# Two gated cross-attention and feed-forward layers over a 77-row context

A Trainium2 kernel in raw Bass, and a series of changes to it. Each change is traced through the code, then its result is given.

The kernel runs `BATCH` = 2 passes, and in each pass every compute queue walks the same stage list `PLAN`, while the sync queue moves rows and context. The 1024 rows are held in `x` as two halves A and B of 512 rows, so that the feed-forward stages of one half run beside the attention stages of the other. Weights and activations are split into a high and a low F32R part, and three products per term accumulate in PSUM banks named `side`, `up`, `att_acc` and `ffn_acc`. Order between queues comes from counted semaphores: `Signal.at(i, *key)` is `i * len(self.keys)` plus the place of the key plus one. Loads and stores count 16 per transfer on their own semaphores, such as `x_in`, `ctx_in` and `x_stored`.

## The inputs

The reference program's inputs, by name, type and shape:

~~~text
x: float32 [2, 1024, 256]
ctx_1024: float32 [2, 77, 256]
mask_BxS2_bk0: bool [2, 77]
mask_1xSxS2_ff0: float32 [1, 1024, 77]
g_xattn: float32 [2]
g_ffn: float32 [2]
L0_xattn_rms_scale: float32 [256]
L0_xattn_q_w: float32 [4, 256, 64]
L0_xattn_kv_w: float32 [2, 1, 256, 64]
L0_xattn_out_w: float32 [4, 64, 256]
L0_ffn_w1: float32 [256, 1024]
L0_ffn_b1: float32 [1024]
L0_ffn_w2: float32 [1024, 256]
L0_ffn_b2: float32 [256]
L1_xattn_kernel_q: float32 [1, 1, 256, 256]
L1_xattn_kernel_k: float32 [1, 1, 256, 256]
L1_xattn_kernel_v: float32 [1, 1, 256, 256]
L1_xattn_bias_q: float32 [256]
L1_xattn_bias_k: float32 [256]
L1_xattn_bias_v: float32 [256]
L1_ffn_wi_w: float32 [1024, 256]
L1_ffn_wo_w: float32 [256, 1024]
L1_ffn_lora_As: float32 [8, 16, 256]
L1_ffn_lora_Bs: float32 [8, 1024, 16]
L1_ffn_top_k_indices: int32 [2]
L1_ffn_top_k_values: float32 [2]
~~~

## The kernel

This version passes the check below. Parts that the changes do not touch are left out, as marked.

~~~python
from contextlib import ExitStack
import numpy as np
import concourse.bass as bass
from concourse import mybir
F32 = mybir.dt.float32
F32R = mybir.dt.float32r
BF16 = mybir.dt.bfloat16
I32 = mybir.dt.int32
U8 = mybir.dt.uint8
ALU = mybir.AluOpType
ACT = mybir.ActivationFunctionType
AX_X = mybir.AxisListType.X
P = 128
BATCH, SEQ, D = 2, 1024, 256
CTX = 77
HEADS, HEAD = 4, 64
PAIR = 2 * CTX
LOGITS = HEADS * CTX
PCH = -(-LOGITS // 3)
PPAD = 3 * PCH
FF = 1024
FCH = FF // P
DCH = D // P
GROUP = 512
TILES = GROUP // P
A, B = 0, 1
EXPERTS, RANK = 8, 16
LORA = 3 * 2 * RANK
RING = 3
MASK_FILL = -2.3819763e+38
LN_EPS, RMS_EPS = 1e-5, 1e-6
C_ID, C_RMS, C_B1, C_GATE, C_BQ, C_BK, C_V, C_LANE = 0, 128, 130, 138, 142, 144, 146, 148
C_B2 = C_LANE + LORA
C_BV = C_B2 + D
C_FILL = C_BV + D
C_END = C_FILL + 2
PREP = {"wq0": 5, "bk16": 8, "gb2": 9, "pick": 16, "wq1": 18, "la": 20, "lb0": 24, "lbd": 28}
def attention0(g):
    return [[("norm", 0, g)], [("lnT", 0, g)], [("q", g)], [("qT", g)], [("lg", g)], [("soft", g)],
            [("pT", g)], [("pv", g)], [("res0", g), ("norm", 1, g)], [("lnT", 1, g)]]
def attention1(g):
    return [[("norm", 2, g)], [("lnT", 2, g)], [("qp", g)], [("sc", g)], [("out", g)], [("res1", g)],
            [("norm", 3, g)], [("lnT", 3, g)], [("u", g)], []]
def ffn0(g):
    steps = []
    for s in range(FCH + 2):
        step = []
        if s < FCH:
            step += [("up0", g, s)]
        if s >= 2:
            step += [("down", 0, g, s - 2)]
        steps.append(step)
    return steps
def ffn1(g):
    steps = []
    for s in range(FCH + 2):
        step = []
        if s < FCH:
            step += [("base1", g, s)]
        if 1 <= s <= FCH:
            step += [("delta1", g, s - 1)]
        if s >= 2:
            step += [("down", 1, g, s - 2)]
        steps.append(step)
    return steps
def beside(main, other):
    out = []
    for m, o in zip(main, other):
        out += m + o
    return out
def flat(steps):
    return [s for step in steps for s in step]
def plan():
    a0 = attention0(A)
    ctx = {0: [("kv",)], 1: [("kvT",)], 3: [("vo",)], 5: [("kp",)], 6: [("vp",)]}
    order = []
    for n, step in enumerate(a0):
        order += step + ctx.get(n, [])
    order += beside(ffn0(A), attention0(B)) + [("resf", 0, A)]
    order += beside(ffn0(B), attention1(A)) + [("resf", 0, B)]
    order += beside(ffn1(A), attention1(B)) + [("resf", 1, A)]
    order += flat(ffn1(B)) + [("resf", 1, B)]
    return order
PLAN = plan()
TILES_OF = {
# ... lines 86 to 99 left out
SIDE = [t for s in PLAN if s[0] in TILES_OF for t in TILES_OF[s[0]](*s[1:])]
assert len(SIDE) % 2 == 0
CHUNKS = [(l, g, c) for l in range(2) for g in (A, B) for c in range(FCH)]
class Signal:
    def __init__(self, sem, keys):
        self.sem, self.keys = sem, list(keys)
        self.number = {k: n for n, k in enumerate(self.keys)}
    def at(self, i, *key):
        return i * len(self.keys) + (self.number[key] + 1)
def gated_flamingo(nc, t_in, x_out):
    with ExitStack() as ctx:
        def sb(name, shape, dt=F32):
            return ctx.enter_context(nc.sbuf_tensor(name, shape, dt))
        def sem(name):
            return ctx.enter_context(nc.semaphore(name))
        def signal(name, keys):
            return Signal(sem(name), keys)
        small = sb("small", [P, C_END])
        rope_q = sb("rope_q", [P, SEQ // P, 2, HEAD])
        rope_k = sb("rope_k", [CTX, 2, 2 * HEAD])
        stage = sb("stage", [P, 2, FF])
        wq0_h, wq0_l = sb("wq0_h", [P, DCH, D], F32R), sb("wq0_l", [P, DCH, D], F32R)
        wq1_h, wq1_l = sb("wq1_h", [P, DCH, D], F32R), sb("wq1_l", [P, DCH, D], F32R)
# ... lines 123 to 162 left out
        def pT_h(g, k):
            return T_h[g][0:PCH, k, :] if k < DCH else T3_h[0:PCH, :]
        def pT_l(g, k):
            return T_l[g][0:PCH, k, :] if k < DCH else T3_l[0:PCH, :]
        q_h, q_l = sb("q_h", [P, 2, GROUP], F32R), sb("q_l", [P, 2, GROUP], F32R)
        probs = sb("probs", [P, TILES, PPAD])
        wide = sb("wide", [P, 2, GROUP])
        st, mv = sb("st", [P, TILES, 6]), sb("mv", [P, TILES, 2])
        var, rstd = sb("var", [P, TILES]), sb("rstd", [P, TILES])
        peak = sb("peak", [P, TILES, HEADS])
        total, inv = sb("total", [P, TILES, HEADS]), sb("inv", [P, TILES, HEADS])
        u3 = [sb(f"u3_{g}", [LORA, GROUP], F32R) for g in (A, B)]
        hid = sb("hid", [P, RING, GROUP])
        hid_h, hid_l = sb("hid_h", [P, RING, GROUP], F32R), sb("hid_l", [P, RING, GROUP], F32R)
        r0 = sb("r0", [P, 2, GROUP])
        flat1 = probs[:, :, :].rearrange("p t s -> p (t s)")[:, 0:2 * GROUP]
        wq0_stage = wide[:, 0, :].rearrange("p (c n) -> p c n", c=DCH)
        wq1_stage = wide[:, 1, :].rearrange("p (c n) -> p c n", c=DCH)
        lora_b = r0[:, :, :].rearrange("p h n -> p (h n)")
        lora_a = hid[:, 0, 0:D]
        side = [ctx.enter_context(nc.psum_tensor(f"side{i}", [P, 512], F32)) for i in range(2)]
        up = [ctx.enter_context(nc.psum_tensor(f"up{i}", [P, 512], F32)) for i in range(2)]
        att_acc = [ctx.enter_context(nc.psum_tensor(f"att_acc{i}", [P, 512], F32)) for i in range(2)]
        ffn_acc = [ctx.enter_context(nc.psum_tensor(f"ffn_acc{i}", [P, 512], F32)) for i in range(2)]
        in_small, in_rope, in_wq0, in_wq1, in_ctxw = sem("in_small"), sem("in_rope"), sem("in_wq0"), sem("in_wq1"), sem("in_ctxw")
        in_outw, in_lora, in_mask1 = sem("in_outw"), sem("in_lora"), sem("in_mask1")
        in_piece = [sem("in_piece0"), sem("in_piece1")]
        piece_hi, piece_lo = sem("piece_hi"), sem("piece_lo")
        prep_dve, prep_act, prep_pool, prep_pe = sem("prep_dve"), sem("prep_act"), sem("prep_pool"), sem("prep_pe")
        GS = (A, B)
        ctx_in, x_in, x_stored = sem("ctx_in"), [sem("x_inA"), sem("x_inB")], [sem("x_stA"), sem("x_stB")]
        def stages(kind):
            return [s for s in PLAN if s[0] == kind]
        norms = [(l, g) for _, l, g in stages("norm")]
        lnT = [(l, g, c) for l, g in norms for c in range(DCH)]
        order_g = {k: [s[1] for s in stages(k)] for k in ("q", "qT", "lg", "soft", "pT", "pv", "res0", "qp", "sc", "out", "res1", "u")}
        side_full = signal("side_full", SIDE)
        acc_full = signal("acc_full", [(s[0], s[1], b) for s in PLAN if s[0] in ("pv", "out") for b in range(2)])
        up_full = signal("up_full", [k for k in CHUNKS])
        delta_full = signal("delta_full", [k for k in CHUNKS if k[0] == 1])
        down_full = signal("down_full", [k for k in CHUNKS])
        xT_hi, xT_lo = signal("xT_hi", lnT), signal("xT_lo", lnT)
        stats, moments, var_ok = signal("stats", norms), signal("moments", norms), signal("var_ok", norms)
        rstd_ok, xn_ok = signal("rstd_ok", norms), signal("xn_ok", norms)
        rot = signal("rot", [(g, h) for g in order_g["q"] for h in range(2)])
        rot_sum = signal("rot_sum", rot.keys)
        qT_hi, qT_lo = signal("qT_hi", rot.keys), signal("qT_lo", rot.keys)
        lg_max = signal("lg_max", [(g, t) for g in order_g["lg"] for t in range(TILES)])
        lg_sub = signal("lg_sub", lg_max.keys)
        exp_ok, sum_ok, inv_ok, prob_ok = (signal(n, [(g,) for g in order_g["soft"]]) for n in ("exp_ok", "sum_ok", "inv_ok", "prob_ok"))
        pT_hi = signal("pT_hi", [(g, k) for g in order_g["pT"] for k in range(3)])
        pT_lo = signal("pT_lo", pT_hi.keys)
        x_att0 = signal("x_att0", [(g, b) for g in order_g["res0"] for b in range(2)])
        x_bias = signal("x_bias", [(g,) for l, g in norms if l == 1])
        qp_ok = signal("qp_ok", [(g, c) for g in order_g["qp"] for c in range(DCH)])
        qp_hi, qp_lo = signal("qp_hi", qp_ok.keys), signal("qp_lo", qp_ok.keys)
        sc_ok, sc_hi, sc_lo = (signal(n, [(g,) for g in order_g["sc"]]) for n in ("sc_ok", "sc_hi", "sc_lo"))
        out_ok = signal("out_ok", [(g, b) for g in order_g["res1"] for b in range(2)])
        x_att1 = signal("x_att1", out_ok.keys)
        u_hi, u_lo = signal("u_hi", [(g,) for g in order_g["u"]]), signal("u_lo", [(g,) for g in order_g["u"]])
        act_ok = signal("act_ok", CHUNKS)
# ... lines 224 to 226 left out
        hid_hi1 = signal("hid_hi1", [k for k in CHUNKS if k[0] == 1])
        hid_lo = signal("hid_lo", CHUNKS)
        x_ffn = signal("x_ffn", [(l, g, b) for l in range(2) for g in GS for b in range(2)])
        c_step = signal("c_step", [(n,) for n in ("stats", "moments", "square", "eps", "mask", "kv", "cos", "sin", "rot")])
        c_rms_ok = signal("c_rms_ok", [()])
        kvT_hi, kvT_lo = signal("kvT_hi", [()]), signal("kvT_lo", [()])
        vo_hi, vo_lo = signal("vo_hi", [(0,), (1,)]), signal("vo_lo", [(0,), (1,)])
        kp_ok, kp_hi, kp_lo = signal("kp_ok", [()]), signal("kp_hi", [()]), signal("kp_lo", [()])
        vp_sum, vp_ok, vp_hi, vp_lo = (signal(n, [()]) for n in ("vp_sum", "vp_ok", "vp_hi", "vp_lo"))
        def freed(tile):
            kind, key = tile[0], tile[1:]
            return {"lnT": (xT_lo, key), "q": (rot, key), "qT": (qT_lo, key), "lg": (lg_sub, key), "pT": (pT_lo, key),
                    "qp": (qp_ok, key), "sc": (sc_ok, key), "u": (u_lo, key), "kv": (c_step, ("kv",)),
                    "kvT": (kvT_lo, ()), "vo": (vo_lo, key), "kp": (kp_ok, ()), "vp": (vp_sum, ())}[kind]
        side_of = {tile: side[n % 2] for n, tile in enumerate(SIDE)}
        slot = {k: n % RING for n, k in enumerate(CHUNKS)}
        before = {k: CHUNKS[n - RING] for n, k in enumerate(CHUNKS) if n >= RING}
        PIECES = [(w_h, w_l, a) for w_h, w_l in ((w1_h, w1_l), (w2_h, w2_l), (wi_h, wi_l), (wo_h, wo_l)) for a in range(2)]
        def half_of(w, a):
            return w[:, a, :] if w.shape[1] == DCH else w[:, a * (FCH // 2):(a + 1) * (FCH // 2), :].rearrange("p c n -> p (c n)")
        block = ctx.enter_context(nc.Block())
        @block.sync
        def _(sp):
            sp.dma_start(small[:, :], t_in["small"]).then_inc(in_small, 16)
            with sp.Fori(0, BATCH) as i:
                sp.wait_ge(x_stored[A], i * 16)
                sp.dma_start(x[:, A, :, :], t_in["x"][bass.ds(i, 1), A, :, :, :].rearrange("o t p d -> p (o t) d")).then_inc(x_in[A], 16)
                sp.wait_ge(vp_sum.sem, i)
                sp.dma_start(ctx_rows[:, :], t_in["ctx"][bass.ds(i, 1), :, :].rearrange("o s d -> (o s) d")).then_inc(ctx_in, 16)
                sp.dma_start(ctx_T[:, :, :], t_in["ctx_T"][bass.ds(i, 1), :, :, :].rearrange("o p c s -> p (o c) s")).then_inc(ctx_in, 16)
                sp.dma_start(mask0[:, :], t_in["mask0"][bass.ds(i, 1), :, :].rearrange("o a s -> (o a) s")).then_inc(ctx_in, 16)
                sp.wait_ge(x_ffn.sem, x_ffn.at(i, 1, A, 1))
                sp.dma_start(x_out[bass.ds(i, 1), A, :, :, :].rearrange("o t p d -> p (o t) d"), x[:, A, :, :]).then_inc(x_stored[A], 16)
            sp.wait_ge(x_stored[A], 16 * BATCH)
            sp.wait_ge(x_stored[B], 16 * BATCH)
        @block.gpsimd
        def _(pool):
            nc.gpsimd.memset(minus_half[:, :], -0.5).then_inc(prep_pool, 1)
            nc.gpsimd.memset(ones3[:, :], 1.0).then_inc(prep_pool, 1)
            nc.gpsimd.memset(kb_h[:, :].bitcast(F32), 0.0).then_inc(prep_pool, 1)
            nc.gpsimd.memset(kb_l[:, :].bitcast(F32), 0.0).then_inc(prep_pool, 1)
            nc.gpsimd.memset(v_pad[:, :, :], 0.0).then_inc(prep_pool, 1)
            nc.gpsimd.memset(probs[:, :, LOGITS:PPAD], 0.0).then_inc(prep_pool, 1)
            pool.wait_ge(prep_pool, 6)
            with pool.Fori(0, BATCH) as i:
                for stage_ in PLAN:
                    kind, key = stage_[0], stage_[1:]
                    if kind == "norm":
                        l, g = key
                        pool.wait_ge(var_ok.sem, var_ok.at(i, l, g))
                        nc.gpsimd.tensor_tensor(rstd[:, :], var[:, :], minus_half[:, :], ALU.pow).then_inc(rstd_ok.sem, 1)
                        if l == 1:
                            pool.wait_ge(xn_ok.sem, xn_ok.at(i, l, g))
                            pool.wait_ge(prep_dve, PREP["gb2"])
                            nc.gpsimd.tensor_tensor(x[:, g, :, :], x[:, g, :, :],
                                                    gb2[:, :].unsqueeze(1).broadcast_to([P, TILES, D]), ALU.add).then_inc(x_bias.sem, 1)
                    elif kind == "kv":
                        pool.wait_ge(c_step.sem, c_step.at(i, "eps"))
                        nc.gpsimd.tensor_tensor(c_rms[:, :], c_sq[:, 1:2], minus_half[0:CTX, 0:1], ALU.pow).then_inc(c_rms_ok.sem, 1)
                    elif kind == "q":
                        g, = key
                        for h in range(2):
                            pool.wait_ge(rot.sem, rot.at(i, g, h))
                            nc.gpsimd.tensor_tensor(xn[:, 2 * h:2 * h + 2, :].rearrange("p t d -> p (t d)"),
                                                    flat1[:, h * 512:(h + 1) * 512], wide[:, h, :], ALU.add).then_inc(rot_sum.sem, 1)
                    elif kind == "qp":
                        g, = key
                        for c in range(DCH):
                            pool.wait_ge(qp_hi.sem, qp_hi.at(i, g, c))
                            nc.gpsimd.tensor_tensor(q_l[:, c, :], flat1[:, c * 512:(c + 1) * 512], q_h[:, c, :].bitcast(F32),
                                                    ALU.subtract).then_inc(qp_lo.sem, 1)
                    elif kind == "res1":
                        g, = key
                        for b in range(2):
                            pool.wait_ge(out_ok.sem, out_ok.at(i, g, b))
                            rows = x[:, g, 2 * b:2 * b + 2, :].rearrange("p t d -> p (t d)")
                            nc.gpsimd.tensor_tensor(rows, rows, wide[:, b, :], ALU.add).then_inc(x_att1.sem, 1)
                    elif kind == "up0" or kind == "delta1":
                        l, (g, c) = int(kind == "delta1"), key
                        s = slot[l, g, c]
                        hi = hid_hi1 if l else hid_hi0
                        pool.wait_ge(hi.sem, hi.at(i, l, g, c))
                        nc.gpsimd.tensor_tensor(hid_l[:, s, :], hid[:, s, :], hid_h[:, s, :].bitcast(F32), ALU.subtract).then_inc(hid_lo.sem, 1)
        @block.scalar
        def _(act):
            act.dma_start(wq0_stage[:, :, :], t_in["wq0"]).then_inc(in_wq0, 16)
            act.dma_start(rope_q[:, :, :, :], t_in["rope_q"]).then_inc(in_rope, 16)
            act.dma_start(rope_k[:, :, :], t_in["rope_k"]).then_inc(in_rope, 16)
            act.dma_start(wkv0[:, :, :], t_in["wkv0"]).then_inc(in_ctxw, 16)
            act.dma_start(wk1[:, :, :], t_in["wk1"]).then_inc(in_ctxw, 16)
            act.dma_start(wv1[:, :, :], t_in["wv1"]).then_inc(in_ctxw, 16)
            act.dma_start(out_w[:, :, :], t_in["out_w"]).then_inc(in_outw, 16)
            act.dma_start(lora_a[:, :], t_in["lora_a"]).then_inc(in_lora, 16)
            act.dma_start(lora_b, t_in["lora_b"]).then_inc(in_lora, 16)
            act.dma_start(topk[:, :], t_in["topk"]).then_inc(in_lora, 16)
            act.dma_start(wq1_stage[:, :, :], t_in["wq1"]).then_inc(in_wq1, 16)
            act.dma_start(mask1[:, :], t_in["mask1"]).then_inc(in_mask1, 16)
            for n in range(2):
                act.dma_start(stage[:, n, :], t_in["pieces"][n]).then_inc(in_piece[n], 16)
            act.wait_ge(in_small, 16)
            nc.scalar.activation(gate[:, :], small[:, C_GATE:C_GATE + 4], ACT.Tanh).then_inc(prep_act, 1)
            for n, (w_h, w_l, a) in enumerate(PIECES):
                act.wait_ge(in_piece[n % 2], 16 * (n // 2 + 1))
                nc.scalar.activation(half_of(w_h, a), stage[:, n % 2, :], ACT.Copy).then_inc(piece_hi, 1)
                if n + 2 < len(PIECES):
                    act.wait_ge(piece_lo, n + 1)
                    act.dma_start(stage[:, n % 2, :], t_in["pieces"][n + 2]).then_inc(in_piece[n % 2], 16)
            with act.Fori(0, BATCH) as i:
                act.wait_ge(x_stored[B], i * 16)
                act.dma_start(x[:, B, :, :], t_in["x"][bass.ds(i, 1), B, :, :, :].rearrange("o t p d -> p (o t) d")).then_inc(x_in[B], 16)
                for stage_ in PLAN:
                    kind, key = stage_[0], stage_[1:]
                    if kind == "lnT":
                        l, g = key
                        for c in range(DCH):
                            act.wait_ge(side_full.sem, side_full.at(i, "lnT", l, g, c))
                            nc.scalar.activation(T_h[g][:, c, :], side_of["lnT", l, g, c][:, :], ACT.Copy).then_inc(xT_hi.sem, 1)
                    elif kind == "qT":
                        g, = key
                        for p in range(2):
                            act.wait_ge(side_full.sem, side_full.at(i, "qT", g, p))
                            nc.scalar.activation(q_h[:, p, :], side_of["qT", g, p][:, :], ACT.Copy).then_inc(qT_hi.sem, 1)
                    elif kind == "soft":
                        g, = key
                        act.wait_ge(lg_sub.sem, lg_sub.at(i, g, TILES - 1))
                        nc.scalar.activation(probs[:, :, 0:LOGITS], probs[:, :, 0:LOGITS], ACT.Exp).then_inc(exp_ok.sem, 1)
                    elif kind == "pT":
                        g, = key
                        for k in range(3):
                            act.wait_ge(side_full.sem, side_full.at(i, "pT", g, k))
                            nc.scalar.activation(pT_h(g, k), side_of["pT", g, k][0:PCH, :], ACT.Copy).then_inc(pT_hi.sem, 1)
                    elif kind == "kvT":
                        act.wait_ge(side_full.sem, side_full.at(i, "kvT"))
# ... lines 360 to 385 left out
                    elif kind == "qp":
                        g, = key
                        for c in range(DCH):
                            act.wait_ge(side_full.sem, side_full.at(i, "qp", g, c))
                            nc.scalar.activation(flat1[:, c * 512:(c + 1) * 512], side_of["qp", g, c][:, :], ACT.Relu,
                                                 bias=small[:, C_BQ + c:C_BQ + c + 1]).then_inc(qp_ok.sem, 1)
                            act.wait_ge(qp_ok.sem, qp_ok.at(i, g, c))
                            nc.scalar.activation(q_h[:, c, :], flat1[:, c * 512:(c + 1) * 512], ACT.Copy).then_inc(qp_hi.sem, 1)
# ... lines 394 to 401 left out
                    elif kind == "up0":
# ... lines 403 to 405 left out
                        if (0, g, c) in before:
                            act.wait_ge(hid_lo.sem, hid_lo.at(i, *before[0, g, c]))
                        nc.scalar.activation(hid[:, s, :], up[c % 2][:, :], ACT.Gelu, bias=small[:, C_B1 + c:C_B1 + c + 1]).then_inc(act_ok.sem, 1)
                    elif kind == "base1":
                        g, c = key
# ... lines 411 to 415 left out
                    elif kind == "delta1":
# ... lines 417 to 420 left out
                        nc.scalar.activation(hid_h[:, s, :], hid[:, s, :], ACT.Copy).then_inc(hid_hi1.sem, 1)
                act.wait_ge(x_ffn.sem, x_ffn.at(i, 1, B, 1))
                act.dma_start(x_out[bass.ds(i, 1), B, :, :, :].rearrange("o t p d -> p (o t) d"), x[:, B, :, :]).then_inc(x_stored[B], 16)
        @block.vector
        def _(dve):
            did = [0]
            def prep(ins, name=None):
                did[0] += 1
                ins.then_inc(prep_dve, 1)
                if name:
                    assert PREP[name] == did[0], (name, did[0])
                dve.wait_ge(prep_dve, did[0])
            v = nc.vector
            dve.wait_ge(in_small, 16)
            prep(v.tensor_scalar(rms1[:, :], small[:, C_RMS:C_RMS + DCH], 1.0, None, ALU.add))
            dve.wait_ge(in_wq0, 16)
            for c in range(DCH):
# ... lines 438 to 441 left out
            for c in range(DCH):
                prep(v.tensor_scalar(wkv0[:, c, :], wkv0[:, c, :], rms1[:, c:c + 1], None, ALU.mult))
            prep(v.tensor_scalar(bk16[:, :], small[:, C_BK:C_BK + DCH], 1.0 / D ** 0.5, None, ALU.mult), "bk16")
            dve.wait_ge(prep_act, 1)
            prep(v.tensor_scalar(gb2[:, :], small[:, C_B2:C_B2 + D], gate[:, 2:3], None, ALU.mult), "gb2")
            dve.wait_ge(in_lora, 48)
            prep(v.tensor_scalar(topk16[:, :], topk[:, :], float(RANK), None, ALU.mult))
            lane = small[:, C_LANE:C_LANE + LORA].rearrange("p (b k r) -> p b k r", b=3, k=2)
            hot = [pick[:, n, :].rearrange("p (b k r) -> p b k r", b=3, k=2) for n in range(3)]
            prep(v.memset(pick[:, :, :], 0.0))
# ... lines 452 to 467 left out
                    prep(v.tensor_copy(lb[:, cols], bank2[h][0:LORA, :]))
                    low = slice(2 * LORA // 3, LORA)
                    prep(v.tensor_tensor(lb[low, cols], bank2[h][low, :], lb[low, cols].bitcast(F32), ALU.subtract),
                         ("lb0", "lbd")[n] if h else None)
            for n, (w_h, w_l, a) in enumerate(PIECES):
                dve.wait_ge(piece_hi, n + 1)
                v.tensor_tensor(half_of(w_l, a), stage[:, n % 2, :], half_of(w_h, a).bitcast(F32), ALU.subtract).then_inc(piece_lo, 1)
            with dve.Fori(0, BATCH) as i:
                for stage_ in PLAN:
                    kind, key = stage_[0], stage_[1:]
                    if kind == "norm":
                        l, g = key
                        if l == 0:
                            dve.wait_ge(x_in[g], i * 16 + 16)
                        elif l == 1:
                            dve.wait_ge(x_att0.sem, x_att0.at(i, g, 1))
                        elif l == 2:
                            dve.wait_ge(x_ffn.sem, x_ffn.at(i, 0, g, 1))
                        else:
                            dve.wait_ge(x_att1.sem, x_att1.at(i, g, 1))
                        for t in range(TILES):
                            last = v.bn_stats(st[:, t, :], x[:, g, t, :])
                        last.then_inc(stats.sem, 1)
                        dve.drain()
                        for t in range(TILES):
                            last = v.bn_aggr(mv[:, t, :], st[:, t, :])
                        last.then_inc(moments.sem, 1)
                        dve.wait_ge(moments.sem, moments.at(i, l, g))
                        if l == 0:
                            v.tensor_scalar(var[:, :], mv[:, :, 1], 1.0 + RMS_EPS, RMS_EPS * LN_EPS, ALU.mult, ALU.add).then_inc(var_ok.sem, 1)
                        else:
                            v.tensor_scalar(var[:, :], mv[:, :, 1], LN_EPS, None, ALU.add).then_inc(var_ok.sem, 1)
                        dve.wait_ge(rstd_ok.sem, rstd_ok.at(i, l, g))
                        for t in range(TILES):
                            last = v.tensor_scalar(xn[:, t, :], x[:, g, t, :], mv[:, t, 0:1], rstd[:, t:t + 1], ALU.subtract, ALU.mult)
                        last.then_inc(xn_ok.sem, 1)
                    elif kind == "lnT":
                        l, g = key
                        for c in range(DCH):
                            dve.wait_ge(xT_hi.sem, xT_hi.at(i, l, g, c))
                            v.tensor_tensor(T_l[g][:, c, :], side_of["lnT", l, g, c][:, :], T_h[g][:, c, :].bitcast(F32),
                                            ALU.subtract).then_inc(xT_lo.sem, 1)
                    elif kind == "kv":
                        dve.wait_ge(ctx_in, i * 48 + 48)
                        v.bn_stats(c_st[:, :], ctx_rows[:, :]).then_inc(c_step.sem, 1)
                        dve.drain()
                        v.bn_aggr(c_mv[:, :], c_st[:, :]).then_inc(c_step.sem, 1)
                        dve.wait_ge(c_step.sem, c_step.at(i, "moments"))
                        v.scalar_tensor_tensor(c_sq[:, 0:1], c_mv[:, 0:1], c_mv[:, 0:1], c_mv[:, 1:2], ALU.mult, ALU.add).then_inc(c_step.sem, 1)
                        dve.wait_ge(c_step.sem, c_step.at(i, "square"))
                        v.tensor_scalar(c_sq[:, 1:2], c_sq[:, 0:1], RMS_EPS, None, ALU.add).then_inc(c_step.sem, 1)
                        for h in range(HEADS):
                            last = v.tensor_scalar(mask_row[:, h * CTX:(h + 1) * CTX], mask0[:, :], small[0:3, C_FILL:C_FILL + 1],
                                                   small[0:3, C_FILL + 1:C_FILL + 2], ALU.mult, ALU.add)
                        last.then_inc(c_step.sem, 1)
                        dve.wait_ge(side_full.sem, side_full.at(i, "kv"))
                        dve.wait_ge(c_rms_ok.sem, c_rms_ok.at(i))
                        v.tensor_scalar(kv[:, :], side_of["kv",][0:CTX, 0:4 * HEAD], c_rms[:, :], None, ALU.mult).then_inc(c_step.sem, 1)
                        dve.wait_ge(c_step.sem, c_step.at(i, "kv"))
                        v.tensor_tensor(k_cos[:, :], kv[:, 0:2 * HEAD], rope_k[:, 0, :], ALU.mult).then_inc(c_step.sem, 1)
                        quarter = kv[:, 0:2 * HEAD].rearrange("p (h a f) -> p h a f", h=2, a=2)
                        sins = rope_k[:, 1, :].rearrange("p (h a f) -> p h a f", h=2, a=2)
                        rots = k_sin[:, :].rearrange("p (h a f) -> p h a f", h=2, a=2)
                        for a in range(2):
                            last = v.tensor_tensor(rots[:, :, a, :], quarter[:, :, 1 - a, :], sins[:, :, a, :], ALU.mult)
                        last.then_inc(c_step.sem, 1)
                        dve.wait_ge(c_step.sem, c_step.at(i, "sin"))
                        v.tensor_tensor(k_cos[:, :], k_cos[:, :], k_sin[:, :], ALU.add).then_inc(c_step.sem, 1)
                    elif kind == "kvT":
                        dve.wait_ge(kvT_hi.sem, kvT_hi.at(i))
# ... lines 538 to 550 left out
                    elif kind == "vp":
                        dve.wait_ge(side_full.sem, side_full.at(i, "vp"))
                        v.tensor_tensor(vp_f[:, :], side_of["vp",][0:CTX, 0:D], small[0:CTX, C_BV:C_BV + D], ALU.add).then_inc(vp_sum.sem, 1)
                        dve.wait_ge(vp_sum.sem, vp_sum.at(i))
                        v.tensor_scalar(vp_f[:, :], vp_f[:, :], 0.0, None, ALU.max).then_inc(vp_ok.sem, 1)
                        dve.wait_ge(vp_hi.sem, vp_hi.at(i))
# ... lines 557 to 634 left out
                    elif kind == "delta1":
# ... lines 636 to 638 left out
                        dve.wait_ge(hid_lo.sem, hid_lo.at(i, *before[1, g, c]))
                        v.tensor_scalar(hid[:, s, :], up[c % 2][:, :], 0.0, small[:, C_V + 1:C_V + 2], ALU.max, ALU.mult).then_inc(second.sem, 1)
                        dve.wait_ge(second.sem, second.at(i, 1, g, c))
                        v.scalar_tensor_tensor(hid[:, s, :], r0[:, c % 2, :], small[:, C_V:C_V + 1], hid[:, s, :], ALU.mult, ALU.add).then_inc(mixed.sem, 1)
                    elif kind == "resf":
                        l, g = key
# ... lines 645 to 647 left out
                        for b in range(2):
                            rows = x[:, g, 2 * b:2 * b + 2, :].rearrange("p t d -> p (t d)")
                            v.scalar_tensor_tensor(rows, ffn_acc[b][:, :], gate[:, 2 + l:3 + l], rows, ALU.mult, ALU.add).then_inc(x_ffn.sem, 1)
        @block.tensor
        def _(pe):
            ident = small[:, C_ID:C_ID + P]
            def mm(out, lhsT, rhs, start=False, stop=False):
                return nc.tensor.matmul(out, lhsT, rhs, start=start, stop=stop, skip_group_check=True)
            def split_mm(out, terms, start=True, stop=True):
                n = 3 * len(terms)
                for k, (lh, ll, rh, rl) in enumerate(terms):
                    for m, (a, b) in enumerate(((lh, rh), (lh, rl), (ll, rh))):
                        at = 3 * k + m
                        last = mm(out, a, b, start=start and at == 0, stop=stop and at == n - 1)
                return last
# ... lines 663 to 671 left out
            pe.wait_ge(prep_pool, 6)
            with pe.Fori(0, BATCH) as i:
                def claim(tile):
                    n = SIDE.index(tile)
                    if n >= 2:
                        sig, k = freed(SIDE[n - 2])
                        pe.wait_ge(sig.sem, sig.at(i, *k))
                    return side_of[tile]
                for stage_ in PLAN:
# ... lines 681 to 695 left out
                    elif kind == "kvT":
                        pe.wait_ge(c_step.sem, c_step.at(i, "rot"))
                        bank = claim(("kvT",))
                        nc.tensor.transpose(bank[:, 0:CTX], k_cos[:, :], ident[0:CTX, 0:CTX])
# ... lines 700 to 825 left out
                    elif kind == "down":
                        l, g, c = key
                        s = slot[l, g, c]
                        if c == 0:
                            pe.wait_ge(piece_lo, 8 if l else 4)
                            if (l, g) != (0, A):
                                prev = (l, A) if g == B else (0, B)
                                pe.wait_ge(x_ffn.sem, x_ffn.at(i, *prev, 1))
                        pe.wait_ge(hid_lo.sem, hid_lo.at(i, l, g, c))
                        w_h, w_l = (wo_h, wo_l) if l else (w2_h, w2_l)
# ... lines 836 to 841 left out
def _rope(positions, scale):
    freq = (2.0 / HEAD * np.arange(HEAD // 2, dtype=np.float32)).astype(np.float32)
    timescale = np.power(np.float32(10000.0), freq)
    angle = (positions.astype(np.float32)[:, None] / timescale).astype(np.float64)
    cos, sin = np.cos(angle) * scale, np.sin(angle) * scale
    return np.stack([np.concatenate([cos, cos], 1), np.concatenate([-sin, sin], 1)], 1).astype(np.float32)
def _fill_parts():
    parts, left = [], np.float32(MASK_FILL)
    for _ in range(3):
        part = (np.array([left], np.float32).view(np.uint32) & np.uint32(0xFFFF0000)).view(np.float32)[0]
        parts.append(part)
        left = np.float32(left - part)
    return parts
_ORDER = ["small", "x", "ctx", "ctx_T", "mask0", "wq0", "rope_q", "rope_k", "wkv0", "wk1", "wv1", "out_w",
          "lora_a", "lora_b", "topk", "wq1", "mask1", "pieces"]
def kernel(x, ctx_1024, mask_BxS2_bk0, mask_1xSxS2_ff0, g_xattn, g_ffn,
           L0_xattn_rms_scale, L0_xattn_q_w, L0_xattn_kv_w, L0_xattn_out_w,
# ... lines 859 to 861 left out
           L1_ffn_wi_w, L1_ffn_wo_w, L1_ffn_lora_As, L1_ffn_lora_Bs, L1_ffn_top_k_indices, L1_ffn_top_k_values):
    import concourse.bacc as _bacc
    from concourse.bass_utils import run_bass_kernel_spmd as _run
    def rows(w):
        w = np.asarray(w)
        return w.reshape(-1, P, w.shape[-1]).transpose(1, 0, 2)
    def everywhere(v):
        return np.broadcast_to(np.asarray(v), (P, np.asarray(v).size))
    small = np.zeros((P, C_END), np.float32)
    small[:, C_ID:C_ID + P] = np.eye(P, dtype=np.float32)
    small[:, C_RMS:C_RMS + DCH] = np.asarray(L0_xattn_rms_scale).reshape(DCH, P).T
    small[:, C_B1:C_B1 + FCH] = np.asarray(L0_ffn_b1).reshape(FCH, P).T
    small[:, C_GATE:C_GATE + 2] = everywhere(g_xattn)
    small[:, C_GATE + 2:C_GATE + 4] = everywhere(g_ffn)
    small[:, C_BQ:C_BQ + DCH] = np.asarray(L1_xattn_bias_q).reshape(DCH, P).T
    small[:, C_BK:C_BK + DCH] = np.asarray(L1_xattn_bias_k).reshape(DCH, P).T
    small[:, C_V:C_V + 2] = everywhere(L1_ffn_top_k_values)
    small[:, C_LANE:C_LANE + LORA] = np.arange(P)[:, None] - np.arange(LORA)[None, :] % RANK
    small[:, C_B2:C_B2 + D] = everywhere(L0_ffn_b2)
    small[:, C_BV:C_BV + D] = everywhere(L1_xattn_bias_v)
    for p, part in enumerate(_fill_parts()):
        small[p, C_FILL], small[p, C_FILL + 1] = -part, part
    kv_w = np.asarray(L0_xattn_kv_w)[:, 0]
    ctx = np.asarray(ctx_1024)
# ... lines 886 to 889 left out
    arrays = {
        "small": small,
        "x": np.asarray(x).reshape(BATCH, 2, TILES, P, D),
        "ctx": ctx,
        "ctx_T": ctx.transpose(0, 2, 1).reshape(BATCH, DCH, P, CTX).transpose(0, 2, 1, 3),
        "mask0": np.broadcast_to(mask0[:, None, :], (BATCH, 3, CTX)),
        "wq0": rows(np.asarray(L0_xattn_q_w).transpose(1, 0, 2).reshape(D, D)),
        "rope_q": _rope(CTX + np.arange(SEQ), 1.0).reshape(SEQ // P, P, 2, HEAD).transpose(1, 0, 2, 3),
# ... lines 898 to 906 left out
        "mask1": np.asarray(mask_1xSxS2_ff0)[0].T,
        "pieces": np.concatenate([up_rows(L0_ffn_w1), down_rows(L0_ffn_w2),
                                  up_rows(np.asarray(L1_ffn_wi_w).T), down_rows(np.asarray(L1_ffn_wo_w).T)]),
    }
    arrays = {n: np.ascontiguousarray(arrays[n]) for n in _ORDER}
    nc = _bacc.Bacc("TRN2", target_bir_lowering=False, num_devices=1)
    t_in = {n: nc.dram_tensor(f"in_{n}", a.shape, U8 if a.dtype == bool else mybir.dt.from_np(a.dtype), kind="ExternalInput").ap() for n, a in arrays.items()}
    x_out = nc.dram_tensor("out_x", (BATCH, 2, TILES, P, D), F32, kind="ExternalOutput").ap()
    gated_flamingo(nc, t_in, x_out)
    r = _run(nc, [{f"in_{n}": a for n, a in arrays.items()}], core_ids=[0])
    return r.results[0]["out_x"].reshape(BATCH, SEQ, D)
~~~

## The check

Each version is built for the chip and then run in the instruction-level simulator with its race detector on. The run must end, and the outputs must be finite and agree with the reference within bounds. A version can fail by a data race (a PSUM bank conflict among them), a semaphore race, a deadlock, NaN or inf, wrong values, a read of memory that it has not written, or a refusal by the build. The simulator fills memory that was never written with NaN and refuses most reads of bytes that still belong to an earlier tile.

## Change 1, to the kernel above

~~~diff
--- before.py
+++ after.py
@@ -186,7 +186,7 @@
         ffn_acc = [ctx.enter_context(nc.psum_tensor(f"ffn_acc{i}", [P, 512], F32)) for i in range(2)]
         in_small, in_rope, in_wq0, in_wq1, in_ctxw = sem("in_small"), sem("in_rope"), sem("in_wq0"), sem("in_wq1"), sem("in_ctxw")
         in_outw, in_lora, in_mask1 = sem("in_outw"), sem("in_lora"), sem("in_mask1")
-        in_piece = [sem("in_piece0"), sem("in_piece1")]
+        in_piece = sem("in_piece")
         piece_hi, piece_lo = sem("piece_hi"), sem("piece_lo")
         prep_dve, prep_act, prep_pool, prep_pe = sem("prep_dve"), sem("prep_act"), sem("prep_pool"), sem("prep_pe")
         GS = (A, B)
@@ -250,12 +250,16 @@
             sp.dma_start(small[:, :], t_in["small"]).then_inc(in_small, 16)
             with sp.Fori(0, BATCH) as i:
                 sp.wait_ge(x_stored[A], i * 16)
+                sp.wait_ge(in_small, 16)
                 sp.dma_start(x[:, A, :, :], t_in["x"][bass.ds(i, 1), A, :, :, :].rearrange("o t p d -> p (o t) d")).then_inc(x_in[A], 16)
                 sp.wait_ge(vp_sum.sem, i)
+                sp.wait_ge(c_step.sem, i * len(c_step.keys))
+                sp.wait_ge(in_small, 16)
                 sp.dma_start(ctx_rows[:, :], t_in["ctx"][bass.ds(i, 1), :, :].rearrange("o s d -> (o s) d")).then_inc(ctx_in, 16)
                 sp.dma_start(ctx_T[:, :, :], t_in["ctx_T"][bass.ds(i, 1), :, :, :].rearrange("o p c s -> p (o c) s")).then_inc(ctx_in, 16)
                 sp.dma_start(mask0[:, :], t_in["mask0"][bass.ds(i, 1), :, :].rearrange("o a s -> (o a) s")).then_inc(ctx_in, 16)
                 sp.wait_ge(x_ffn.sem, x_ffn.at(i, 1, A, 1))
+                sp.wait_ge(in_small, 16)
                 sp.dma_start(x_out[bass.ds(i, 1), A, :, :, :].rearrange("o t p d -> p (o t) d"), x[:, A, :, :]).then_inc(x_stored[A], 16)
             sp.wait_ge(x_stored[A], 16 * BATCH)
             sp.wait_ge(x_stored[B], 16 * BATCH)
@@ -322,15 +326,15 @@
             act.dma_start(wq1_stage[:, :, :], t_in["wq1"]).then_inc(in_wq1, 16)
             act.dma_start(mask1[:, :], t_in["mask1"]).then_inc(in_mask1, 16)
             for n in range(2):
-                act.dma_start(stage[:, n, :], t_in["pieces"][n]).then_inc(in_piece[n], 16)
+                act.dma_start(stage[:, n, :], t_in["pieces"][n]).then_inc(in_piece, 16)
             act.wait_ge(in_small, 16)
             nc.scalar.activation(gate[:, :], small[:, C_GATE:C_GATE + 4], ACT.Tanh).then_inc(prep_act, 1)
             for n, (w_h, w_l, a) in enumerate(PIECES):
-                act.wait_ge(in_piece[n % 2], 16 * (n // 2 + 1))
+                act.wait_ge(in_piece, 16 * (n + 1))
                 nc.scalar.activation(half_of(w_h, a), stage[:, n % 2, :], ACT.Copy).then_inc(piece_hi, 1)
                 if n + 2 < len(PIECES):
                     act.wait_ge(piece_lo, n + 1)
-                    act.dma_start(stage[:, n % 2, :], t_in["pieces"][n + 2]).then_inc(in_piece[n % 2], 16)
+                    act.dma_start(stage[:, n % 2, :], t_in["pieces"][n + 2]).then_inc(in_piece, 16)
             with act.Fori(0, BATCH) as i:
                 act.wait_ge(x_stored[B], i * 16)
                 act.dma_start(x[:, B, :, :], t_in["x"][bass.ds(i, 1), B, :, :, :].rearrange("o t p d -> p (o t) d")).then_inc(x_in[B], 16)
@@ -488,7 +492,8 @@
                         for t in range(TILES):
                             last = v.bn_stats(st[:, t, :], x[:, g, t, :])
                         last.then_inc(stats.sem, 1)
-                        dve.drain()
+                        dve.wait_ge(stats.sem, stats.at(i, l, g))
+                        dve.wait_ge(in_small, 16)
                         for t in range(TILES):
                             last = v.bn_aggr(mv[:, t, :], st[:, t, :])
                         last.then_inc(moments.sem, 1)
@@ -510,7 +515,8 @@
                     elif kind == "kv":
                         dve.wait_ge(ctx_in, i * 48 + 48)
                         v.bn_stats(c_st[:, :], ctx_rows[:, :]).then_inc(c_step.sem, 1)
-                        dve.drain()
+                        dve.wait_ge(c_step.sem, c_step.at(i, "stats"))
+                        dve.wait_ge(in_small, 16)
                         v.bn_aggr(c_mv[:, :], c_st[:, :]).then_inc(c_step.sem, 1)
                         dve.wait_ge(c_step.sem, c_step.at(i, "moments"))
                         v.scalar_tensor_tensor(c_sq[:, 0:1], c_mv[:, 0:1], c_mv[:, 0:1], c_mv[:, 1:2], ALU.mult, ALU.add).then_inc(c_step.sem, 1)
~~~

The change gives all staged weight pieces one semaphore, `in_piece`, replaces both `dve.drain()` calls with semaphore waits, and adds waits on `in_small` and `c_step` to the sync queue. Two things are to be checked: whether `in_piece` at `16 * (n + 1)` means that piece `n` has fully landed in `stage`, and whether the wait on `stats` puts every write of `st` before `bn_aggr` reads it.

Before the piece loop, `act.dma_start(stage[:, n, :], t_in["pieces"][n]).then_inc(in_piece, 16)` is issued for n = 0 and n = 1 with no wait between them. Each transfer adds 16, so the two bring `in_piece` to 32. For n = 0 the loop waits for `16 * (n + 1)`, which is 16, and then copies `stage[:, 0, :]`. The Trainium skill's page "DMA: Bandwidth & Descriptors" states that, with two transfers in flight on one semaphore, engine completions of the second can fill the count meant for the first. Sixteen can thus come from a mix of both, while part of `stage[:, 0, :]` is still to land.

At the second place the fourth of the `TILES` = 4 `bn_stats` carries the only increment of `stats`. The Vector queue is strict FIFO, so its completion follows the other three, and that place holds.

What breaks is the wait on `in_piece` at 16: it does not name piece 0, and the scalar queue may read bytes that are still being written.

Verdict: it fails with a semaphore race.

Result: the version failed with a semaphore race.

~~~text
SemaphoreRace: Activation (I-305) waits for semaphore $108 in_piece >= 16, which can be met by Activation (I-300) (incremented it to 16) and also by Activation (I-301) (incremented it to 32): on hardware the wait may pass after either.
~~~

## Change 2, to the kernel above

~~~diff
--- before.py
+++ after.py
@@ -247,16 +247,29 @@
         block = ctx.enter_context(nc.Block())
         @block.sync
         def _(sp):
-            sp.dma_start(small[:, :], t_in["small"]).then_inc(in_small, 16)
-            with sp.Fori(0, BATCH) as i:
-                sp.wait_ge(x_stored[A], i * 16)
-                sp.dma_start(x[:, A, :, :], t_in["x"][bass.ds(i, 1), A, :, :, :].rearrange("o t p d -> p (o t) d")).then_inc(x_in[A], 16)
-                sp.wait_ge(vp_sum.sem, i)
+            def load_context(i):
                 sp.dma_start(ctx_rows[:, :], t_in["ctx"][bass.ds(i, 1), :, :].rearrange("o s d -> (o s) d")).then_inc(ctx_in, 16)
                 sp.dma_start(ctx_T[:, :, :], t_in["ctx_T"][bass.ds(i, 1), :, :, :].rearrange("o p c s -> p (o c) s")).then_inc(ctx_in, 16)
                 sp.dma_start(mask0[:, :], t_in["mask0"][bass.ds(i, 1), :, :].rearrange("o a s -> (o a) s")).then_inc(ctx_in, 16)
+            def load_rows(i, g):
+                sp.dma_start(x[:, g, :, :], t_in["x"][bass.ds(i, 1), g, :, :, :].rearrange("o t p d -> p (o t) d")).then_inc(x_in[g], 16)
+            def store_rows(i, g):
+                sp.dma_start(x_out[bass.ds(i, 1), g, :, :, :].rearrange("o t p d -> p (o t) d"), x[:, g, :, :]).then_inc(x_stored[g], 16)
+            load_rows(0, A)
+            sp.dma_start(small[:, :], t_in["small"]).then_inc(in_small, 16)
+            load_context(0)
+            load_rows(0, B)
+            with sp.Fori(0, BATCH - 1) as i:
+                sp.wait_ge(vp_sum.sem, i + 1)
+                load_context(i + 1)
                 sp.wait_ge(x_ffn.sem, x_ffn.at(i, 1, A, 1))
-                sp.dma_start(x_out[bass.ds(i, 1), A, :, :, :].rearrange("o t p d -> p (o t) d"), x[:, A, :, :]).then_inc(x_stored[A], 16)
+                store_rows(i, A)
+                sp.wait_ge(x_stored[A], i * 16 + 16)
+                load_rows(i + 1, A)
+                sp.wait_ge(x_stored[B], i * 16 + 16)
+                load_rows(i + 1, B)
+            sp.wait_ge(x_ffn.sem, BATCH * len(x_ffn.keys) - 2)
+            store_rows(BATCH - 1, A)
             sp.wait_ge(x_stored[A], 16 * BATCH)
             sp.wait_ge(x_stored[B], 16 * BATCH)
         @block.gpsimd
@@ -332,8 +345,6 @@
                     act.wait_ge(piece_lo, n + 1)
                     act.dma_start(stage[:, n % 2, :], t_in["pieces"][n + 2]).then_inc(in_piece[n % 2], 16)
             with act.Fori(0, BATCH) as i:
-                act.wait_ge(x_stored[B], i * 16)
-                act.dma_start(x[:, B, :, :], t_in["x"][bass.ds(i, 1), B, :, :, :].rearrange("o t p d -> p (o t) d")).then_inc(x_in[B], 16)
                 for stage_ in PLAN:
                     kind, key = stage_[0], stage_[1:]
                     if kind == "lnT":
~~~

The change issues the first loads ahead of the sync loop, moves the loads of `x[:, B]` to the sync queue, and has each pass load the next batch. Two things are to be checked: whether `vp_sum` at `i + 1` means that all reads of `ctx_rows`, `ctx_T` and `mask0` have ended, and whether each `load_rows` overwrites its half of `x` only after that half's store has completed.

`vp_sum` has one key, so batch i brings it to i + 1, and the sync queue waits for that before `load_context(i + 1)`. The vector queue reads `ctx_rows` in `bn_stats` and `mask0` in the four mask instructions, all in stage `kv`. Its wait for `c_step.at(i, "kv")` asks for the sixth count of the batch, behind the first and fifth, which those reads raise. `plan()` puts `kv` at step 0 and `vp` at step 6. Before `vp_sum` rises, the queue also waits for `side_full.at(i, "vp")`. That tile is the last context product, and matmuls complete in program order, so `ctx_T` is finished with too.

`x_ffn` has eight keys. The store of A waits for 6, the last `resf` write of A, and `load_rows(1, A)` waits for `x_stored[A]` at 16, which that store supplies. The scalar queue stores B after `x_ffn` reaches 8, and `load_rows(1, B)` waits for `x_stored[B]` at 16. The closing store waits for 2 * 8 - 2 = 14, which equals `x_ffn.at(1, 1, A, 1)`.

Verdict: it passes the check.

Result: the version passed the check.

## Change 3, to the kernel above

~~~diff
--- before.py
+++ after.py
@@ -488,7 +488,8 @@
                         for t in range(TILES):
                             last = v.bn_stats(st[:, t, :], x[:, g, t, :])
                         last.then_inc(stats.sem, 1)
-                        dve.drain()
+                        dve.wait_ge(stats.sem, stats.at(i, l, g))
+                        dve.wait_ge(in_small, 16)
                         for t in range(TILES):
                             last = v.bn_aggr(mv[:, t, :], st[:, t, :])
                         last.then_inc(moments.sem, 1)
@@ -510,7 +511,8 @@
                     elif kind == "kv":
                         dve.wait_ge(ctx_in, i * 48 + 48)
                         v.bn_stats(c_st[:, :], ctx_rows[:, :]).then_inc(c_step.sem, 1)
-                        dve.drain()
+                        dve.wait_ge(c_step.sem, c_step.at(i, "stats"))
+                        dve.wait_ge(in_small, 16)
                         v.bn_aggr(c_mv[:, :], c_st[:, :]).then_inc(c_step.sem, 1)
                         dve.wait_ge(c_step.sem, c_step.at(i, "moments"))
                         v.scalar_tensor_tensor(c_sq[:, 0:1], c_mv[:, 0:1], c_mv[:, 0:1], c_mv[:, 1:2], ALU.mult, ALU.add).then_inc(c_step.sem, 1)
~~~

The change replaces the two `dve.drain()` calls between `bn_stats` and `bn_aggr` with waits on `stats` and `c_step`, each followed by a wait on `in_small`. Two things are to be checked: whether the increment on the last `bn_stats` covers all `TILES` writes of `st` before `bn_aggr` reads them, and whether `c_step.at(i, "stats")` is the count at which `c_st` is written in batch `i`.

Four `bn_stats` write the four slices of `st`, and `last.then_inc(stats.sem, 1)` puts the single increment on the fourth. `stats` has eight keys, four norms of two halves, numbered in the order of `PLAN`, so `stats.at(i, l, g)` is met by this stage's fourth instruction and by no earlier one. The Trainium skill's page "PSUM — Partial Sum Buffer" states that the Vector queue is strict FIFO and that an increment attached to an engine instruction fires on its completion. The fourth completes behind the other three, so all of `st` is written when `bn_aggr` is issued.

`c_step` has nine keys, and stage `kv` holds nine increments, all on the vector queue. Batch i therefore starts from i * 9. The key "stats" is the first, so the wait asks for i * 9 + 1, that is 1 and then 10, and the `bn_stats` that writes `c_st` supplies exactly that count.

The added waits on `in_small` ask for 16, a count that `dve.wait_ge(in_small, 16)` at the head of the vector block has already met.

Verdict: it passes the check.

Result: the version passed the check.
